# A change to a kernel

A Trainium2 kernel in raw Bass. Each change is traced through the code before it is run; then its result is given, and at the end why.

## The inputs

From the reference program:

~~~python
kernel_name = 'mk_xattn_ffn_d2_seqx_r4_33d37f'
~~~

The reference program's inputs, by name, type and shape:

~~~text
x: float32 [8, 256, 256]
ctx_1024: float32 [8, 256, 256]
L0_xattn_ln1_w: float32 [256]
L0_xattn_ln1_b: float32 [256]
L0_xattn_ln2_w: float32 [256]
L0_xattn_ln2_b: float32 [256]
L0_xattn_Wq: float32 [256, 1024]
L0_xattn_Wkv: float32 [256, 2048]
L0_xattn_Wo: float32 [1024, 256]
L0_ffn_w_router: float32 [16, 256]
L0_ffn_gate_up_proj: float32 [16, 256, 1024]
L0_ffn_down_proj: float32 [16, 512, 256]
L0_ffn_w_gate: float32 [512, 256]
L0_ffn_w_up: float32 [512, 256]
L0_ffn_w_down: float32 [256, 512]
L1_xattn_Wq: float32 [256, 256]
L1_xattn_bq: float32 [256]
L1_xattn_Wk: float32 [256, 256]
L1_xattn_bk: float32 [256]
L1_xattn_Wv: float32 [256, 256]
L1_xattn_bv: float32 [256]
L1_xattn_Wo: float32 [256, 256]
L1_xattn_bo: float32 [256]
L1_ffn_gate_w: float32 [8, 256]
L1_ffn_w_gate: float32 [8, 1024, 256]
L1_ffn_w_up: float32 [8, 1024, 256]
L1_ffn_w_down: float32 [8, 256, 1024]
~~~

## The kernel

This version passes the check below. Parts that the changes do not touch are left out, as marked.

~~~python
import math
from contextlib import ExitStack
import concourse.bass as bass
from concourse import mybir
F32 = mybir.dt.float32
F32R = mybir.dt.float32r
BF16 = mybir.dt.bfloat16
I32 = mybir.dt.int32
U32 = mybir.dt.uint32
ALU = mybir.AluOpType
ACT = mybir.ActivationFunctionType
AX = mybir.AxisListType
P = 128
EPS = 1e-5
# ... lines 15 to 42 left out
def attend_latents(nc, g, io):
    NB, S, D, KC = g.NB, g.S, g.D, g.KC
# ... lines 45 to 50 left out
    with ExitStack() as ctx:
        def sb(name, shape, dt=F32):
            return ctx.enter_context(nc.sbuf_tensor(name, shape, dt))
        def psum(name, shape):
            return ctx.enter_context(nc.psum_tensor(name, shape, F32))
        def sem(name):
            return ctx.enter_context(nc.semaphore(name))
        both, xn = sb("a_both", [P, 4, D]), sb("a_xn", [P, 4, D])
        halved = sb("a_halved", [P, 4, D // 2])
        stats, mv, first_chain = sb("a_stats", [P, 4, 6]), sb("a_mv", [P, 4, 2]), sem("a_first_chain")
        mean, rstd = sb("a_mean", [P, 4]), sb("a_rstd", [P, 4])
        var, tmp, guess = sb("a_var", [P, 4]), sb("a_tmp", [P, 4]), sb("a_guess", [P, 4], I32)
# ... lines 63 to 110 left out
        with nc.Block() as block:
            @block.sync
            def _(sp):
# ... lines 114 to 154 left out
            def _(pool):
                link = Chain(pool, chain)
                def root(n, dst, var, tmp, guess):
                    link(pool.tensor_scalar(guess, var.bitcast(I32), -0.5, float(0x5f3759df), ALU.mult, ALU.add))
                    src = guess.bitcast(F32)
                    for i in range(3):
                        link(pool.tensor_tensor(tmp, src, src, ALU.mult))
                        link(pool.tensor_tensor(tmp, tmp, var, ALU.mult))
                        link(pool.tensor_scalar(tmp, tmp, -0.5, 1.5, ALU.mult, ALU.add))
                        link(pool.tensor_tensor(dst, src, tmp, ALU.mult))
                        src = dst
# ... lines 166 to 172 left out
                def centre(b):
                    link.restart()
                    pool.wait_ge(loaded, 48 * (b + 1))
                    link(pool.tensor_scalar(mean[:, :], total_of(both[:, :, :], halved[:, :, :]), 1.0 / D, None, ALU.mult))
                    wait(pool, inputs_turned, KC * b)
                    link(pool.tensor_tensor(xn[:, :, :], both[:, :, :], mean[:, :].unsqueeze(2).to_broadcast([P, 4, D]), ALU.subtract))
                    link(pool.tensor_tensor(both[:, :, :], xn[:, :, :], xn[:, :, :], ALU.mult))
                def scale(b):
                    sums = total_of(both[:, :, :], halved[:, :, :])
                    pool.tensor_scalar(var[:, 0:2], sums[:, 0:2], 1.0 / D, EPS, ALU.mult, ALU.add)
                    link(pool.tensor_scalar(var[:, 2:4], sums[:, 2:4], (1.0 + EPS) / D, EPS * EPS, ALU.mult, ALU.add))
                    root(4, rstd[:, :], var[:, :], tmp[:, :], guess[:, :])
                    pool.tensor_tensor(xn[:, :, :], xn[:, :, :], rstd[:, :].unsqueeze(2).to_broadcast([P, 4, D]), ALU.mult).then_inc(normed, 1)
                def measure(b):
                    at = bass.ds(2 * b, 2)
                    pool.wait_ge(added, b + 1)
                    link(pool.tensor_copy(done[:, :, :], g.x[:, at, :]))
                    link(pool.tensor_scalar(next_mean[:, :], total_of(done[:, :, :], halved[:, 0:2, :]), 1.0 / D, None, ALU.mult))
                    link(pool.tensor_tensor(done[:, :, :], done[:, :, :], next_mean[:, :].unsqueeze(2).to_broadcast([P, 2, D]), ALU.subtract))
                    link(pool.tensor_tensor(done[:, :, :], done[:, :, :], done[:, :, :], ALU.mult))
                    link(pool.tensor_scalar(next_var[:, :], total_of(done[:, :, :], halved[:, 0:2, :]), 1.0 / D, EPS, ALU.mult, ALU.add))
                    root(2, next_rstd[:, :], next_var[:, :], next_tmp[:, :], next_guess[:, :])
                    pool.tensor_copy(g.mean[:, at], next_mean[:, :])
                    pool.tensor_copy(g.rstd[:, at], next_rstd[:, :])
                def low_kv(b, bp, kc):
                    pool.wait_ge(kvh_set, KC * b + kc + 1)
                    pool.tensor_tensor(kvT_l[bp][:, kc, :], full[:, kc, :], kvT_h[bp][:, kc, :],
                                       ALU.subtract).then_inc(kvl_set, 1)
                def low_o(b, r):
                    pool.wait_ge(oh_set, PAIRS * b + r + 1)
                    pool.tensor_tensor(o_l[:, r, :], o_full[r % 4][:, :], o_h[:, r, :], ALU.subtract).then_inc(ol_set, 1)
                def split_piece(i):
# ... lines 205 to 209 left out
                    else:
                        full_w = raw[i % 2][:, 0:PAIRS * D // 2].rearrange("p (r n) -> p r n", r=PAIRS // 2)
                        rows = slice((i - PIECES) * PAIRS // 2, (i - PIECES + 1) * PAIRS // 2)
# ... lines 213 to 215 left out
                    pool.tensor_tensor(low, full_w, high, ALU.subtract).then_inc(w_ready, 1)
                def step(b, bp, first, last):
                    for r in range(PAIRS):
                        if r in (5, 6) and last < 2:
                            low_kv(b + 1, 1 - bp, r - 5)
                        if r >= 2:
                            low_o(b, r - 2)
# ... lines 223 to 233 stand in the diff
                pool.affine_select(out=g.ident[:, :], in_=g.ident[:, :], compare_op=ALU.not_equal, fill=1.0,
                                   base=0, pattern=[[-1, P]], channel_multiplier=1).then_inc(ident_set, 1)
                for par in range(2):
                    pool.memset(q_l[par][:, :, :].bitcast(F32), 0.0).then_inc(zeroed, 1)
                pool.memset(zeros[:, :], 0.0).then_inc(zeroed, 1)
                split_piece(0)
                for kc in range(KC):
                    low_kv(0, 0, kc)
                for i in range(1, PIECES + OUT_PIECES):
                    split_piece(i)
# ... lines 244 to 250 stand in the diff
                    passes = [(s, m) for (sh, sl), (mh, ml) in pairs for s, m in ((sh, mh), (sh, ml), (sl, mh))]
                    for i, (s, m) in enumerate(passes):
                        ins = pe.matmul(out, s, m, start=(i == 0), stop=(i == len(passes) - 1))
                    return ins
                def project(out, which, r, bp, at):
                    cols = slice(r * P, (r + 1) * P)
                    return threefold(out, [((w_h[:, which, kc, cols], w_l[:, which, kc, cols]),
                                            (kvT_h[bp][:, kc, at], kvT_l[bp][:, kc, at])) for kc in range(KC)])
                def project_q(b, r, bp):
                    project(q_p[:, 0:S], 0, r, bp, slice(S, N)).then_inc(q_done, 1)
                def project_k(b, r, bp, starting):
# ... lines 262 to 264 left out
                    project(k_p[:, :], 1, r, bp, slice(0, N)).then_inc(k_done, 1)
                def project_v(b, group, half, bp, starting):
# ... lines 267 to 272 left out
                    cols = slice(2 * P * group, 2 * P * (group + 1))
                    for c2 in range(2):
                        keys = slice((2 * half + c2) * P, (2 * half + c2 + 1) * P)
# ... lines 276 to 278 left out
                def score(b, r, j):
                    h, rows = j // 2, slice(j % 2 * P, (j % 2 + 1) * P)
# ... lines 281 to 322 left out
                def step(b, bp, first, last):
                    for r in range(PAIRS):
                        prev, nxt = before(b, r, first), after(b, r, bp, last)
# ... lines 326 to 372 left out
            def _(act):
                def high_kv(b, bp, kc):
                    act.wait_ge(filled, KC * b + kc + 1)
                    act.activation(kvT_h[bp][:, kc, :], full[:, kc, :], ACT.Copy).then_inc(kvh_set, 1)
# ... lines 377 to 389 left out
                def set_v(b, group, half):
# ... lines 391 to 393 left out
                    act.activation(v[group % 2][:, 2 * half:2 * half + 2, :], v_p[:, :, :], ACT.Copy).then_inc(v_set, 1)
# ... lines 395 to 401 left out
                def spread(b, r):
# ... lines 403 to 405 left out
                    act.activation(inverses[r % 2][:, :, :, :],
                                   inverse[:, r % 2, :, :].unsqueeze(3).to_broadcast([P, 2, 2, DH]),
                                   ACT.Copy).then_inc(spread_set, 1)
                def set_even(b, r, j):
# ... lines 410 to 412 left out
                    act.activation(probsT[r % 2][j // 2][:, :, 0:P], turned_p[0][:, :, :], ACT.Copy).then_inc(even_set, 1)
                def high_o(b, r):
# ... lines 415 to 417 left out
                    act.activation(o_h[:, r, :], o_full[r % 4][:, :], ACT.Copy).then_inc(oh_set, 1)
                def step(b, bp, first, last):
                    for r in range(PAIRS):
                        prev, nxt = before(b, r, first), after(b, r, bp, last)
# ... lines 422 to 460 left out
            def _(dve):
                def normalise_first():
# ... lines 463 to 472 left out
                    link(dve.tensor_scalar(guess[:, :], var[:, :].bitcast(I32), 1, None, ALU.logical_shift_right))
                    link(dve.tensor_scalar(guess[:, :], guess[:, :], -1, 0x5f3759df, ALU.mult, ALU.add))
                    src = guess[:, :].bitcast(F32)
                    for i in range(3):
                        link(dve.tensor_tensor(tmp[:, :], src, src, ALU.mult))
                        link(dve.tensor_tensor(tmp[:, :], tmp[:, :], var[:, :], ALU.mult))
                        link(dve.tensor_scalar(tmp[:, :], tmp[:, :], -0.5, 1.5, ALU.mult, ALU.add))
                        link(dve.tensor_tensor(rstd[:, :], src, tmp[:, :], ALU.mult))
                        src = rstd[:, :]
                    for t in range(4):
                        ins = dve.tensor_scalar(xn[:, t, :], both[:, t, :], mv[:, t, 0:1], rstd[:, t:t + 1], ALU.subtract, ALU.mult)
                    ins.then_inc(normed, 1)
                def fill(b, kc):
                    dve.wait_ge(inputs_turned, KC * b + kc + 1)
                    wait(dve, kvl_set, KC * (b - 1) + kc + 1)
                    for which in range(2):
                        at = slice(which * S, (which + 1) * S)
# ... lines 490 to 492 left out
                def low_q(b, r):
                    dve.wait_ge(qh_set, PAIRS * b + r + 1)
                    for h, half in enumerate(halves):
                        ins = dve.scalar_tensor_tensor(q_l[r % 2][half, h, :], q_p[half, 0:S], QSCALE,
                                                       q_hh[r % 2][half, h, :], ALU.mult, ALU.subtract)
                    ins.then_inc(ql_set, 1)
                def low_k(b, r):
                    dve.wait_ge(kh_set, PAIRS * b + r + 1)
                    for h, half in enumerate(halves):
                        ins = dve.tensor_tensor(k_hl[r % 2][h][halves[1 - h], :], k_p[half, :],
                                                k_hl[r % 2][h][half, :], ALU.subtract)
                    ins.then_inc(kl_set, 1)
                def maximum(b, r, j):
                    dve.wait_ge(s_done, 4 * (PAIRS * b + r) + j + 1)
                    dve.tensor_reduce(negmax[:, j:j + 1], scores[j % 2][:, :], AX.X, ALU.max,
# ... lines 508 to 513 left out
                def set_odd(b, r, j):
                    s = PAIRS * b + r
                    dve.wait_ge(t_done, 4 * s + j + 1)
                    wait(dve, o_done, s - 1)
                    dve.tensor_copy(probsT[r % 2][j // 2][:, :, P:2 * P], turned_p[1][:, :, :]).then_inc(odd_set, 1)
# ... lines 519 to 528 left out
                    dve.tensor_tensor(rows, rows, sums, ALU.add).then_inc(added, 1)
                def step(b, bp, first, last):
                    for r in range(PAIRS):
                        prev, nxt = before(b, r, first), after(b, r, bp, last)
                        maximum(b, r, 0)
# ... lines 534 to 543 stand in the diff
                        maximum(b, r, 3)
                        if prev:
                            set_out(*prev)
                        set_odd(b, r, 1)
                        if r == 2 and not first:
# ... lines 549 to 551 left out
                dve.memset(g.eps[:, :], EPS)
# ... lines 553 to 561 left out
                set_odd(NB - 1, PAIRS - 1, 3)
                set_out(NB - 1, PAIRS - 1)
                add(NB - 1)
class Norm:
    def __init__(self, ctx, nc, g, name):
        def sb(what, shape, dt):
            return [ctx.enter_context(nc.sbuf_tensor(f"{name}_{what}{i}", shape, dt)) for i in range(2)]
        def sem(what):
            return ctx.enter_context(nc.semaphore(f"{name}_{what}"))
        self.g = g
        NT = g.NT
        def of_tiles(what, shape):
            return ctx.enter_context(nc.sbuf_tensor(f"{name}_{what}", shape, F32))
        self.stats, self.mv = of_tiles("stats", [P, NT, 6]), of_tiles("mv", [P, NT, 2])
        self.std, self.rstd, self.tmp = of_tiles("std", [P, NT]), of_tiles("rstd", [P, NT]), of_tiles("tmp", [P, NT])
# ... lines 577 to 582 left out
    def moments(self, dve, link):
        for t in range(self.g.NT):
            ins = dve.bn_stats(self.stats[:, t, :], self.g.x[:, t, :])
        link(ins)
        for t in range(self.g.NT):
            ins = dve.bn_aggr(self.mv[:, t, :], self.stats[:, t, :])
        ins.then_inc(self.have_var, 1)
        dve.wait_ge(self.have_std, 1)
        inverse_root(dve, link, self.rstd[:, :], self.std[:, :], self.mv[:, :, 1], self.tmp[:, :])
    def root(self, act):
        act.wait_ge(self.have_var, 1)
        act.activation(self.std[:, :], self.mv[:, :, 1], ACT.Sqrt, bias=self.g.eps[:, 0:1]).then_inc(self.have_std, 1)
    def apply(self, dve, b, par):
        wait(dve, self.turned, b - 1)
        for t in range(2):
            ins = dve.tensor_scalar(self.xn[par][:, t, :], self.g.x[:, bass.ds(2 * b + t, 1), :],
                                    self.mv[:, bass.ds(2 * b + t, 1), 0:1], self.rstd[:, bass.ds(2 * b + t, 1)],
                                    ALU.subtract, ALU.mult)
        ins.then_inc(self.normed, 1)
# ... lines 602 to 604 left out
        for kc in range(self.g.KC):
# ... lines 606 to 612 left out
    def take_high(self, act, b, par):
        act.wait_ge(self.filled, b + 1)
        act.activation(self.g.xT_h[:, :, bass.ds(b * self.g.S, self.g.S)], self.full[par][:, :, :],
                       ACT.Copy).then_inc(self.high, 1)
    def take_low(self, pool, b, par):
        at = bass.ds(b * self.g.S, self.g.S)
        pool.wait_ge(self.high, b + 1)
        pool.tensor_tensor(self.g.xT_l[:, :, at], self.full[par][:, :, :], self.g.xT_h[:, :, at],
                           ALU.subtract).then_inc(self.low, 1)
def batches(eng, NB, step):
    def body(i, first, last):
        step(2 * i, 0, first, 1 if last else 0)
        step(2 * i + 1, 1, False, 2 if last else 0)
    unrolled(eng, NB // 2, body)
def run_mixture(nc, g, io):
    NB, S, NT, E, D, KC, F, BLOCKS = g.NB, g.S, g.NT, g.E, g.D, g.KC, g.F, g.BLOCKS
    FC = F // P
    N = 512
    TILES = N // P
    GROUPS = NT // TILES
    EARLY = 4
    AHEAD = 3
    with ExitStack() as ctx:
        def sb(name, shape, dt=F32):
            return ctx.enter_context(nc.sbuf_tensor(name, shape, dt))
        def psum(name, shape):
            return ctx.enter_context(nc.psum_tensor(name, shape, F32))
        def sem(name):
            return ctx.enter_context(nc.semaphore(name))
        top, score = sb("r_top", [P, NT]), sb("r_score", [P, NT])
        order, first = sb("r_order", [P, E]), sb("r_first", [P, NT])
        hot, hot_b = sb("r_hot", [P, NT, E]), sb("r_hot_b", [P, NT, E], BF16)
        before_w, ones_w = sb("r_before_w", [P, P], BF16), sb("r_ones_w", [P, P], BF16)
        within, sums = sb("r_within", [P, NT, E]), [sb(f"r_sums{i}", [P, NT, E]) for i in range(2)]
        tile_sum = sb("r_tile_sum", [P, NT, E])
        padded_i, padded = sb("r_padded_i", [P, E], I32), sb("r_padded", [P, E])
        ends = [sb(f"r_ends{i}", [P, E]) for i in range(2)]
        starts, row = sb("r_starts", [P, E]), sb("r_row", [P, NT])
# ... lines 651 to 654 left out
        hid_h, hid_l = sb("s_hid_h", [P, FC, N], F32R), sb("s_hid_l", [P, FC, N], F32R)
        rows, rowsT = [sb(f"e_rows{i}", [P, D]) for i in range(AHEAD)], [sb(f"e_rowsT{i}", [P, KC, P]) for i in range(2)]
        w_in, w_out = [sb(f"e_w_in{i}", [P, KC, 2 * F]) for i in range(AHEAD)], [sb(f"e_w_out{i}", [P, FC, D]) for i in range(AHEAD)]
        e_silu, e_hidden = [sb(f"e_silu{i}", [P, FC, P]) for i in range(2)], [sb(f"e_hidden{i}", [P, FC, P]) for i in range(2)]
        result = [sb(f"e_result{i}", [P, D]) for i in range(2)]
        stats, mv = sb("g_stats", [P, TILES, 6]), sb("g_mv", [P, TILES, 2])
        var, tmp, guess = sb("g_var", [P, TILES]), sb("g_tmp", [P, TILES]), sb("g_guess", [P, TILES], I32)
# ... lines 662 to 668 stand in the diff
        gate_ps, up_ps = [psum(f"m_gate{i}", [P, N]) for i in range(2)], [psum(f"m_up{i}", [P, N]) for i in range(2)]
# ... lines 670 to 676 stand in the diff
        x_normed, x_turned, x_high, x_low, logits_done = sem("x_normed"), sem("x_turned"), sem("x_high"), sem("x_low"), sem("r_logits_done")
        top_set, score_set, scaled = sem("r_top_set"), sem("r_score_set"), sem("r_scaled")
        row_set, blocks_set, scattered, chain = sem("r_row_set"), sem("r_blocks_set"), sem("r_scattered"), sem("r_chain")
        gated, upped, silu_set, hidden_set = sem("s_gated"), sem("s_upped"), sem("s_silu_set"), sem("s_hidden_set")
        high, low, summed, added = sem("s_high"), sem("s_low"), sem("s_summed"), sem("s_added")
# ... lines 682 to 695 left out
        with nc.Block() as block:
            @block.sync
            def _(sp):
# ... lines 699 to 708 left out
                sp.dma_start(router[:, :, :], io["L0_ffn_w_router_T"].rearrange("(c p) e -> p c e", p=P)).then_inc(r_in, 16)
                sp.wait_ge(sl_set, 4)
                for dst, name in zip(raw, ("Wq", "Wk", "Wv", "Wo")):
                    sp.dma_start(dst, io[f"L1_xattn_{name}_T"].rearrange("(c p) n -> p c n", p=P)).then_inc(raw_in, 16)
                sp.dma_start(g.bias_q[:, :], io["L1_xattn_bq"]).then_inc(raw_in, 16)
                sp.dma_start(g.bias_k[:, :], io["L1_xattn_bk"]).then_inc(raw_in, 16)
                sp.dma_start(g.bias_v[:, :], io["L1_xattn_bv"].partition_broadcast(P)).then_inc(raw_in, 16)
# ... lines 716 to 722 stand in the diff
                    load_rows(j)
                sp.wait_ge(hidden_set, FC * EARLY)
                load_weights(2)
                for j in range(AHEAD, BLOCKS):
# ... lines 727 to 729 left out
            def _(pool):
                for i in range(len(SPLITS)):
                    high_w, low_w, raw_w = SPLITS[i]
                    pool.wait_ge(sh_set, i + 1)
# ... lines 734 to 740 stand in the diff
                          allow_small_or_imprecise_dtypes=True).then_inc(const_set, 1)
                pool.memset(ones_w[:, :], 1.0).then_inc(ones_set, 1)
                pool.wait_ge(ones_set, 1)
                pool.affine_select(out=before_w[:, :], in_=ones_w[:, :], compare_op=ALU.is_gt, fill=0.0,
                                   base=0, pattern=[[1, P]], channel_multiplier=-1).then_inc(const_set, 1)
                pool.wait_ge(row_set, 1)
                for t in range(NT):
# ... lines 748 to 750 left out
                for n, (high_w, low_w) in enumerate(splits):
                    pool.wait_ge(wh_set, n + 1)
                    pool.tensor_tensor(low_w[:, :, :], raw[n], high_w[:, :, :], ALU.subtract).then_inc(wl_set, 1)
# ... lines 754 to 758 left out
                for t in range(NT):
                    if t < TILES * EARLY:
# ... lines 761 to 767 left out
            def _(pe):
                def product(out, i, n, done):
                    grp, c = n // FC, n % FC
                    at = slice(grp * N, (grp + 1) * N)
                    passes = [(w, x, kc) for kc in range(KC)
                              for w, x in ((sw_h, g.xT_h), (sw_h, g.xT_l), (sw_l, g.xT_h))]
                    for k, (w, x, kc) in enumerate(passes):
                        ins = pe.matmul(out[:, :], w[i][:, kc, c * P:(c + 1) * P], x[:, kc, at],
                                        start=(k == 0), stop=(k == len(passes) - 1))
                    ins.then_inc(done, 1)
                def down(grp):
                    pe.wait_ge(low, FC * (grp + 1))
                    wait(pe, added, grp)
                    passes = [(h, w, c) for c in range(FC)
                              for h, w in ((hid_h, sw_h), (hid_h, sw_l), (hid_l, sw_h))]
                    for t in range(TILES):
                        for k, (h, w, c) in enumerate(passes):
                            ins = pe.matmul(sum_ps[t // 2][:, t % 2, :], h[:, c, t * P:(t + 1) * P], w[2][:, c, :],
                                            start=(k == 0), stop=(k == len(passes) - 1))
# ... lines 787 to 791 left out
                        for t in range(2):
                            ins = pe.transpose(small[b % 2][:, kc, t * P:(t + 1) * P],
                                               g.xn[:, 2 * b + t, kc * P:(kc + 1) * P], g.ident[:, :])
                    ins.then_inc(x_turned, 1)
                def find_logits(b):
# ... lines 797 to 806 stand in the diff
                    wait(pe, hidden_set, n - 1)
                    if n % FC == 0 and n // FC * 2 < NB:
                        pe.wait_ge(x_low, 2 * (n // FC) + 2)
                    if n == 0:
                        pe.wait_ge(sl_set, 1)
                    product(gate_ps[n % 2], 0, n, gated)
                    if n < NB // 2:
                        if n == 0:
                            pe.wait_ge(rl_set, 1)
# ... lines 816 to 825 left out
                    if n % FC == 0 and n > first:
                        if n == FC:
                            pe.wait_ge(sl_set, 4)
                            pe.wait_ge(hot_set, 1)
                        down(n // FC - 1)
# ... lines 831 to 841 left out
                def expand(out, j, half, done):
                    for f in range(FC):
# ... lines 844 to 848 left out
                def contract(j):
# ... lines 850 to 852 left out
                    for c in range(FC):
                        ins = pe.matmul(result_ps, e_hidden[j % 2][:, c, :], w_out[j % AHEAD][:, c, :],
                                        start=(c == 0), stop=(c == FC - 1))
# ... lines 856 to 866 left out
                for n in range(FC * EARLY):
                    shared(n, 0)
                    if n == FC:
                        count()
                down(EARLY - 1)
# ... lines 872 to 885 left out
                for n in range(FC * EARLY, FC * GROUPS):
                    shared(n, FC * EARLY)
                if EARLY < GROUPS:
# ... lines 889 to 893 left out
            def _(act):
                def silu_of(n):
                    act.wait_ge(gated, n + 1)
                    wait(act, hidden_set, n - 1)
                    act.activation(silu[n % 2][:, :], gate_ps[n % 2][:, :], ACT.Silu).then_inc(silu_set, 1)
                def high_of(n):
                    act.wait_ge(hidden_set, n + 1)
                    wait(act, summed, n // FC)
                    act.activation(hid_h[:, n % FC, :], hidden[n % 2][:, :], ACT.Copy).then_inc(high, 1)
                def weigh_rows(tiles):
                    for t in tiles:
                        act.activation(g.xn[:, t, :], g.xn[:, t, :], ACT.Copy, scale=score[:, t:t + 1]).then_inc(scaled, 1)
                def take_result(j):
                    act.wait_ge(e_summed, j + 1)
                    wait(act, stored[j % 2], 16 * (j // 2))
                    act.activation(result[j % 2][:, :], result_ps, ACT.Copy).then_inc(result_set, 1)
                def apply(b):
                    grp = b // 2
                    act.wait_ge(rstd_set, grp + 1)
                    wait(act, turned, b - 1)
                    for t in range(2):
                        i = b % 2 * 2 + t
                        ins = act.activation(xn[b % 2][:, t, :], g.x[:, 2 * b + t, :], ACT.Identity,
                                             bias=shift[grp % 2][:, i:i + 1], scale=rstd[grp % 2][:, i:i + 1])
                    ins.then_inc(normed, 1)
                def high_x(b):
                    act.wait_ge(turned, b + 1)
                    act.activation(g.xT_h[:, :, b * S:(b + 1) * S], small[b % 2][:, :, :], ACT.Copy).then_inc(xh_set, 1)
                def high_w(i):
                    act.activation(SPLITS[i][0], SPLITS[i][2], ACT.Copy).then_inc(sh_set, 1)
                def take_high(b):
                    act.wait_ge(x_turned, b + 1)
# ... lines 926 to 932 stand in the diff
                high_w(2)
                high_w(3)
                for n in range(FC * EARLY):
                    silu_of(n)
                    if 2 * n + 2 < NB:
                        take_high(2 * n + 2)
                    if n == 4:
                        act.wait_ge(top_set, 1)
                        act.activation(score[:, :], top[:, :], ACT.Sigmoid).then_inc(score_set, 1)
# ... lines 942 to 946 left out
                    if n in range(4, 8):
                        weigh_rows(range((n - 4) * NT // 4, (n - 3) * NT // 4))
                    elif n >= 8:
                        if n == 8:
                            act.wait_ge(raw_set, 1)
                        if n - 8 < len(splits):
                            act.activation(splits[n - 8][0][:, :, :], raw[n - 8], ACT.Copy).then_inc(wh_set, 1)
# ... lines 954 to 961 left out
                for n in range(FC * EARLY, FC * GROUPS):
                    silu_of(n)
                    high_of(n)
                apply(0)
                apply(1)
                for b in range(NB):
                    high_x(b)
                    if b + 2 < NB:
                        apply(b + 2)
            @block.vector
            def _(dve):
# ... lines 973 to 975 left out
                def along(ap, n):
                    return ap.unsqueeze(2).to_broadcast([P, ap.shape[-1], n])
                def running(bufs, at, n):
                    src, k = 0, 1
                    while k < n:
                        a, b = bufs[src], bufs[1 - src]
                        dve.tensor_copy(at(b, 0, k), at(a, 0, k))
                        link(dve.tensor_tensor(at(b, k, n), at(a, k, n), at(a, 0, n - k), ALU.add))
                        src, k = 1 - src, 2 * k
                    return bufs[src]
                upto, end = sums[(NT - 1).bit_length() % 2], ends[(E - 1).bit_length() % 2]
# ... lines 987 to 995 stand in the diff
                        link(dve.tensor_tensor(hot[:, :, :], hot[:, :, :], along(first[:, :], E), ALU.is_equal))
                        dve.tensor_copy(hot_b[:, :, :], hot[:, :, :]).then_inc(hot_set, 1)
                    elif part == 1:
                        dve.wait_ge(counted, 1)
                        dve.tensor_copy(within[:, :, :], count_ps)
                        dve.tensor_copy(tile_sum[:, :, :], total_ps)
                        link(dve.tensor_copy(sums[0][:, :, :], total_ps))
                        running(sums, lambda a, i, j: a[:, i:j, :], NT)
                    elif part == 2:
                        link(dve.tensor_tensor(within[:, :, :], within[:, :, :], tile_sum[:, :, :], ALU.subtract))
                        link(dve.tensor_tensor(within[:, :, :], within[:, :, :], upto[:, :, :], ALU.add))
                        link(dve.tensor_scalar(padded[:, :], upto[:, NT - 1, :], float(P - 1), None, ALU.add))
                        link(dve.tensor_copy(padded_i[:, :], padded[:, :]))
                        shift_by = P.bit_length() - 1
                        link(dve.tensor_scalar(padded_i[:, :], padded_i[:, :], shift_by, shift_by,
                                               ALU.logical_shift_right, ALU.logical_shift_left))
# ... lines 1012 to 1014 left out
                        link(dve.tensor_tensor(starts[:, :], end[:, :], padded[:, :], ALU.subtract))
                    elif part == 3:
                        link(dve.tensor_tensor(within[:, :, :], within[:, :, :], over(starts[:, :], NT), ALU.add))
                        link(dve.tensor_tensor(within[:, :, :], within[:, :, :], hot[:, :, :], ALU.mult))
                        link(dve.tensor_reduce(row[:, :], within[:, :, :], AX.X, ALU.add))
                        dve.tensor_copy(g.row_of[:, :], row[:, :]).then_inc(row_set, 1)
                    elif part == 4:
                        link(dve.tensor_tensor(past[:, :, :], along(block_start[:, :], E), over(end[:, :], BLOCKS), ALU.is_ge))
                        link(dve.tensor_reduce(block_f[:, :], past[:, :, :], AX.X, ALU.add))
# ... lines 1024 to 1026 left out
                    dve.wait_ge(raw_in, 16 * 8)
                    dve.tensor_scalar(raw[0], raw[0], 1.0 / D ** 0.5, None, ALU.mult)
                    dve.tensor_scalar(g.bias_q[:, :], g.bias_q[:, :], 1.0 / D ** 0.5, None, ALU.mult).then_inc(raw_set, 1)
                def apply(b):
                    for t in range(2 * b, 2 * b + 2):
# ... lines 1032 to 1037 stand in the diff
                    dve.tensor_tensor(g.xT_l[:, :, at], small[b % 2][:, :, :], g.xT_h[:, :, at], ALU.subtract).then_inc(x_low, 1)
                def shared(n):
                    if 2 * n + 2 < NB:
                        take_low(2 * n + 2)
                        if 2 * n + 4 < NB:
                            apply(2 * n + 4)
# ... lines 1044 to 1046 left out
                    dve.tensor_tensor(hidden[n % 2][:, :], up_ps[n % 2][:, :], silu[n % 2][:, :], ALU.mult).then_inc(hidden_set, 1)
                    dve.wait_ge(high, n + 1)
                    dve.tensor_tensor(hid_l[:, n % FC, :], hidden[n % 2][:, :], hid_h[:, n % FC, :],
                                      ALU.subtract).then_inc(low, 1)
                    if 2 * n + 3 < NB:
                        take_low(2 * n + 3)
                        if 2 * n + 5 < NB:
                            apply(2 * n + 5)
                def add(grp):
                    dve.wait_ge(summed, grp + 1)
                    if grp >= EARLY:
                        dve.wait_ge(routed[grp], 16 * TILES)
                    for i in range(2):
                        at = slice(grp * TILES + 2 * i, grp * TILES + 2 * i + 2)
                        ins = dve.tensor_tensor(g.x[:, at, :], g.x[:, at, :], sum_ps[i][:, :, :], ALU.add)
# ... lines 1062 to 1066 left out
                def normalise(grp):
                    if grp < EARLY:
# ... lines 1069 to 1071 left out
                    for t in range(TILES):
                        ins = dve.bn_stats(stats[:, t, :], g.x[:, grp * TILES + t, :])
                    link(ins)
                    for t in range(TILES):
                        ins = dve.bn_aggr(mv[:, t, :], stats[:, t, :])
                    link(ins)
                    link(dve.tensor_scalar(var[:, :], mv[:, :, 1], EPS, None, ALU.add))
                    link(dve.tensor_scalar(guess[:, :], var[:, :].bitcast(I32), 1, None, ALU.logical_shift_right))
                    link(dve.tensor_scalar(guess[:, :], guess[:, :], -1, 0x5f3759df, ALU.mult, ALU.add))
                    wait(dve, normed, 2 * grp - 2)
                    src, dst = guess[:, :].bitcast(F32), rstd[grp % 2][:, :]
                    for _ in range(3):
                        link(dve.tensor_tensor(tmp[:, :], src, src, ALU.mult))
                        link(dve.tensor_tensor(tmp[:, :], tmp[:, :], var[:, :], ALU.mult))
                        link(dve.tensor_scalar(tmp[:, :], tmp[:, :], -0.5, 1.5, ALU.mult, ALU.add))
                        link(dve.tensor_tensor(dst, src, tmp[:, :], ALU.mult))
                        src = dst
                    dve.scalar_tensor_tensor(shift[grp % 2][:, :], mv[:, :, 0], -1.0, dst, ALU.mult, ALU.mult).then_inc(rstd_set, 1)
                def low_x(b):
# ... lines 1091 to 1102 stand in the diff
                        route(n - 3)
                    elif n == 8:
                        scale_queries()
                    if n % FC == 1 and n > FC:
                        add(n // FC - 1)
                add(EARLY - 1)
# ... lines 1109 to 1117 left out
                for n in range(FC * EARLY, FC * GROUPS):
                    shared(n)
                    if n % FC == 1 and n > FC * (EARLY + 1):
                        add(n // FC - 1)
                normalise(0)
                normalise(1)
                for b in range(NB):
                    low_x(b)
                    grp = b // 2 + 2
                    if b % 2 and grp < GROUPS:
                        if grp >= EARLY:
                            add(grp)
                        normalise(grp)
def attend_context(nc, g, io):
    NB, S, D, KC = g.NB, g.S, g.D, g.KC
    HEADS, DH, PAD = 16, 16, 32
    FOUR, STEPS, PER = 4, 8, P // DH
    with ExitStack() as ctx:
        def sb(name, shape, dt=F32):
            return ctx.enter_context(nc.sbuf_tensor(name, shape, dt))
        def psum(name, shape):
            return ctx.enter_context(nc.psum_tensor(name, shape, F32))
        def sem(name):
            return ctx.enter_context(nc.semaphore(name))
# ... lines 1142 to 1171 left out
        with nc.Block() as block:
            @block.sync
            def _(sp):
# ... lines 1175 to 1178 left out
            def _(pool):
# ... lines 1180 to 1185 left out
                def low_ctx(b):
                    pool.wait_ge(ctxh_set, b + 1)
                    pool.tensor_tensor(ctx_l[b % 2][:, :, :], ctx_raw[:, :, :], ctx_h[b % 2][:, :, :],
                                       ALU.subtract).then_inc(ctxl_set, 1)
# ... lines 1190 to 1196 left out
                def low_o(b, m):
                    pool.wait_ge(oh_set, KC * b + m + 1)
                    pool.tensor_tensor(o_l[:, m, :], o_full[m][:, :], o_h[:, m, :], ALU.subtract).then_inc(ol_set, 1)
# ... lines 1200 to 1229 left out
            def _(act):
                def high_ctx(b):
                    act.wait_ge(ctx_in, 16 * b + 16)
                    wait(act, v_done, b - 1)
                    act.activation(ctx_h[b % 2][:, :, :], ctx_raw[:, :, :], ACT.Copy).then_inc(ctxh_set, 1)
# ... lines 1235 to 1256 left out
                def high_o(b, m):
# ... lines 1258 to 1260 left out
                    act.activation(o_h[:, m, :], o_full[m][:, :], ACT.Copy).then_inc(oh_set, 1)
# ... lines 1262 to 1280 left out
            def _(pe):
                def threefold(out, stationary, moving, kcs):
                    passes = [(s, m) for kc in kcs
# ... lines 1284 to 1390 left out
            def _(dve):
# ... lines 1392 to 1431 left out
                dve.tensor_reduce(mask[:, :], bands[:, :].rearrange("p (r e) -> p e r", e=2), AX.X, ALU.add).then_inc(mask_set, 1)
# ... lines 1433 to 1458 left out
def norm_and_gate(nc, g, io):
    NB, S, KC, E = g.NB, g.S, g.KC, g.E2
    with ExitStack() as ctx:
        def sem(name):
            return ctx.enter_context(nc.semaphore(name))
        gate = ctx.enter_context(nc.sbuf_tensor("k_gate", [P, KC, E], F32))
        logit_ps = [ctx.enter_context(nc.psum_tensor(f"k_logit{i}", [P, 2, E], F32)) for i in range(2)]
# ... lines 1466 to 1469 left out
        with nc.Block() as block:
            @block.sync
            def _(sp):
# ... lines 1473 to 1479 left out
            def _(act):
                def take_logits(b, par):
                    act.wait_ge(logit_done, b + 1)
                    act.activation(g.logits2[:, :, bass.ds(b, 1), :].rearrange("p t b e -> p t (b e)"),
                                   logit_ps[par][:, :, :], ACT.Copy).then_inc(logit_set, 1)
                def step(b, par, first, last):
                    act.wait_ge(norm.normed, b + 1)
                    act.activation(g.xn[:, bass.ds(2 * b, 2), :], norm.xn[par][:, :, :], ACT.Copy).then_inc(kept, 1)
# ... lines 1488 to 1493 left out
            def _(pe):
# ... lines 1495 to 1510 left out
            def _(dve):
# ... lines 1512 to 1540 left out
def choose_and_run(nc, g, io):
    NB, S, D, KC, E, SLOTS = g.NB, g.S, g.D, g.KC, g.E2, g.SLOTS
# ... lines 1543 to 1545 left out
    TILES = N // P
    W = 2 * KC * P + D
    RAWS = 4
    with ExitStack() as ctx:
        def sb(name, shape, dt=F32):
            return ctx.enter_context(nc.sbuf_tensor(name, shape, dt))
        def psum(name, shape):
            return ctx.enter_context(nc.psum_tensor(name, shape, F32))
        def sem(name):
            return ctx.enter_context(nc.semaphore(name))
# ... lines 1556 to 1574 left out
        sum_ps = [psum(f"n_sum{i}", [P, 2, D]) for i in range(TILES // 2)]
# ... lines 1576 to 1582 left out
        silu_set, hidden_set, high, low = sem("n_silu_set"), sem("n_hidden_set"), sem("n_high"), sem("n_low")
# ... lines 1584 to 1588 left out
        def along(ap):
            return ap.unsqueeze(2).to_broadcast([P, 2 * NB, E])
        with nc.Block() as block:
            @block.sync
            def _(sp):
# ... lines 1594 to 1598 left out
            def _(pool):
                def low_w(c):
                    pool.wait_ge(wh_set, c + 1)
                    pool.tensor_tensor(w_l[c % RAWS][:, :], raw[c % RAWS][:, :], w_h[c % RAWS][:, :],
                                       ALU.subtract).then_inc(wl_set, 1)
# ... lines 1604 to 1633 left out
            def _(act):
                def high_w(c):
                    act.wait_ge(raw_in[c % RAWS], 16 * (c // RAWS + 1))
                    wait(act, downed, c - RAWS + 1)
                    act.activation(w_h[c % RAWS][:, :], raw[c % RAWS][:, :], ACT.Copy).then_inc(wh_set, 1)
# ... lines 1639 to 1646 left out
                for e in range(E):
                    for m in range(CHUNKS):
                        c = CHUNKS * e + m
                        act.wait_ge(gated, c + 1)
                        wait(act, hidden_set, c - 1)
# ... lines 1652 to 1654 left out
                        act.wait_ge(hidden_set, c + 1)
                        wait(act, downed, c - 1)
                        act.activation(hid_h[m % 2][:, :], hidden[m % 2][:, :], ACT.Copy).then_inc(high, 1)
# ... lines 1658 to 1660 left out
            def _(pe):
# ... lines 1662 to 1670 left out
                def product(out, e, m, at, done):
                    passes = [(w, x, kc) for kc in range(KC)
# ... lines 1673 to 1677 left out
                def down(c):
# ... lines 1679 to 1683 left out
                    for t in range(TILES):
                        of = slice(t * P, (t + 1) * P)
                        passes = ((hid_h, w_h), (hid_h, w_l), (hid_l, w_h))
# ... lines 1687 to 1700 left out
                for e in range(E):
                    pe.wait_ge(xl_set, e + 1)
                    for m in range(CHUNKS):
                        c = CHUNKS * e + m
                        pe.wait_ge(wl_set, c + 1)
                        wait(pe, hidden_set, c - 1)
# ... lines 1707 to 1714 left out
            def _(dve):
# ... lines 1716 to 1732 left out
                dve.tensor_tensor(affinity, by_token, along(inverse[:, :]), ALU.mult).then_inc(ready, 1)
# ... lines 1734 to 1754 left out
                for e in range(E):
                    for m in range(CHUNKS):
# ... lines 1757 to 1760 left out
                        dve.tensor_tensor(hidden[m % 2][:, :], up_ps[m % 2][:, :], silu[m % 2][:, :],
                                          ALU.mult).then_inc(hidden_set, 1)
                        dve.wait_ge(high, c + 1)
                        dve.tensor_tensor(hid_l[m % 2][:, :], hidden[m % 2][:, :], hid_h[m % 2][:, :],
                                          ALU.subtract).then_inc(low, 1)
# ... lines 1766 to 1770 left out
def clear_semaphores(nc):
# ... lines 1772 to 1778 left out
    with nc.Block() as block:
        @block.sync
        def _(sp):
            for first, last in runs:
                sp.sem_clear(range(first, last + 1))
def program(nc, io):
    g = Shared()
    g.NB, g.S, g.D = io["x"].shape
    g.KC, g.NT = g.D // P, g.NB * g.S // P
    g.E, _, two_f = io["L0_ffn_gate_up_proj"].shape
# ... lines 1789 to 1791 left out
    g.I, g.SLOTS = chunks * P, g.S // g.E2 * 2
# ... lines 1793 to 1795 left out
    with ExitStack() as whole:
        def keep(ctx, name, shape, dt=F32):
            return ctx.enter_context(nc.sbuf_tensor(name, shape, dt))
# ... lines 1799 to 1802 left out
        g.mean, g.rstd = keep(whole, "mean", [P, g.NT]), keep(whole, "rstd", [P, g.NT])
# ... lines 1804 to 1870 left out
~~~

## The check

Each version is built for the chip and then run in the instruction-level simulator with its race detector on. The run must end, and the outputs must be finite and agree with the reference within bounds. A version can fail by a data race, a semaphore race, a deadlock, NaN or inf, wrong values, a read of memory that it has not written, or a refusal by the build. The simulator fills memory that was never written with NaN and refuses most reads of bytes that still belong to an earlier tile.

## Change 1, to the kernel above

~~~diff
--- before.py
+++ after.py
@@ -223,11 +223,11 @@
                         elif not first:
                             low_o(b - 1, PAIRS + r - 2)
                         if last < 2:
+                            if r == 1:
+                                centre(b + 1)
                             if r == 2:
-                                centre(b + 1)
-                            if r == 3:
                                 scale(b + 1)
-                        if r == 4 and not first:
+                        if r == 6 and not first:
                             measure(b - 1)
                 pool.memset(g.ident[:, :], 0.0).then_inc(ident_set, 1)
                 pool.wait_ge(ident_set, 1)
@@ -244,7 +244,6 @@
                 batches(pool, NB, step)
                 for r in range(PAIRS - 2, PAIRS):
                     low_o(NB - 1, r)
-                measure(NB - 1)
             @block.tensor
             def _(pe):
                 def threefold(out, pairs):
@@ -534,10 +533,10 @@
                         if prev:
                             invert(*prev)
                         maximum(b, r, 1)
+                        if prev:
+                            set_odd(*prev, 3)
                         if nxt:
                             low_k(*nxt[:2])
-                        if prev:
-                            set_odd(*prev, 3)
                         maximum(b, r, 2)
                         if nxt:
                             low_q(*nxt[:2])
@@ -662,7 +661,7 @@
         rstd, shift = [sb(f"g_rstd{i}", [P, TILES]) for i in range(2)], [sb(f"g_shift{i}", [P, TILES]) for i in range(2)]
         xn = [sb(f"g_xn{i}", [P, 2, D]) for i in range(2)]
         raw = [w[:, i * KC * D:(i + 1) * KC * D].rearrange("p (c n) -> p c n", c=KC) for w in g.spare for i in range(2)]
-        router, router_h, router_l = (sb(f"r_router{i}", [P, KC, E], dt) for i, dt in enumerate((F32, F32R, F32R)))
+        router, router_hl = sb("r_router", [P, KC, E]), sb("r_router_hl", [P, KC, 2, E], F32R)
         SPLITS = [(g.shared_h[i][:, :, :], g.shared_l[i][:, :, :], g.shared_raw[i]) for i in range(2)]
         SPLITS += [(g.shared_h[2][:, 2 * i:2 * i + 2, :], g.shared_l[2][:, 2 * i:2 * i + 2, :], g.shared_raw[2 + i]) for i in range(2)]
         splits = [(g.w_h[i], g.w_l[i]) for i in range(3)] + [(g.out_h, g.out_l)]
@@ -670,7 +669,8 @@
         sum_ps = [psum(f"m_sum{i}", [P, 2, D]) for i in range(2)]
         small = [psum(f"m_small{i}", [P, KC, S]) for i in range(2)]
         count_ps, total_ps = (small[0][:, i, :].rearrange("p (t e) -> p t e", e=E) for i in range(2))
-        logits = sum_ps[1][:, 0, :].rearrange("p (t e) -> p t e", e=E)
+        logit_ps = sum_ps[1][:, :, :].rearrange("p i (t h e) -> p (i t) h e", h=2, e=E)
+        logits = within
         rowsT_ps, result_ps = small[0][:, :, 0:P], small[1][:, 0, :]
         const_set, ones_set, hot_set, counted = sem("r_const_set"), sem("r_ones_set"), sem("r_hot_set"), sem("r_counted")
         r_in, sh_set, sl_set, rh_set, rl_set = sem("r_in"), sem("s_sh_set"), sem("s_sl_set"), sem("r_rh_set"), sem("r_rl_set")
@@ -716,7 +716,7 @@
                 sp.dma_start(g.bias_o[:, :], io["L1_xattn_bo"].partition_broadcast(P)).then_inc(raw_in, 16)
                 sp.wait_ge(blocks_set, 1)
                 load_weights(0)
-                sp.wait_ge(hidden_set, FC * EARLY - 4)
+                sp.wait_ge(hidden_set, FC * EARLY - 2)
                 load_weights(1)
                 sp.wait_ge(scattered, 16 * NT)
                 for j in range(AHEAD):
@@ -734,7 +734,7 @@
                     pool.tensor_tensor(low_w, raw_w, high_w, ALU.subtract).then_inc(sl_set, 1)
                     if i == 1:
                         pool.wait_ge(rh_set, 1)
-                        pool.tensor_tensor(router_l[:, :, :], router[:, :, :], router_h[:, :, :], ALU.subtract).then_inc(rl_set, 1)
+                        pool.tensor_tensor(router_hl[:, :, 1, :], router[:, :, :], router_hl[:, :, 0, :], ALU.subtract).then_inc(rl_set, 1)
                 pool.iota(order[:, :], [[-1, E]], base=E, channel_multiplier=0,
                           allow_small_or_imprecise_dtypes=True).then_inc(const_set, 1)
                 pool.iota(block_start[:, :], [[P, BLOCKS]], base=0, channel_multiplier=0,
@@ -797,10 +797,9 @@
                     pe.wait_ge(x_low, b + 1)
                     for t in range(2 * b, 2 * b + 2):
                         at = slice(t * P, (t + 1) * P)
-                        passes = [(x, w, kc) for kc in range(KC)
-                                  for x, w in ((g.xT_h, router_h), (g.xT_h, router_l), (g.xT_l, router_h))]
-                        for k, (x, w, kc) in enumerate(passes):
-                            ins = pe.matmul(logits[:, t, :], x[:, kc, at], w[:, kc, :], start=(k == 0), stop=(k == len(passes) - 1))
+                        for kc in range(KC):
+                            pe.matmul(logit_ps[:, t, :, :], g.xT_h[:, kc, at], router_hl[:, kc, :, :], start=(kc == 0), stop=False)
+                            ins = pe.matmul(logit_ps[:, t, 0, :], g.xT_l[:, kc, at], router_hl[:, kc, 0, :], start=False, stop=(kc == KC - 1))
                     if b == NB - 1:
                         ins.then_inc(logits_done, 1)
                 def shared(n, first):
@@ -926,7 +925,7 @@
                     act.activation(g.xT_h[:, :, b * S:(b + 1) * S], small[b % 2][:, :, :], ACT.Copy).then_inc(x_high, 1)
                 high_w(0)
                 act.wait_ge(r_in, 16)
-                act.activation(router_h[:, :, :], router[:, :, :], ACT.Copy).then_inc(rh_set, 1)
+                act.activation(router_hl[:, :, 0, :], router[:, :, :], ACT.Copy).then_inc(rh_set, 1)
                 take_high(0)
                 high_w(1)
                 take_high(1)
@@ -987,9 +986,11 @@
                 def route(part):
                     if part == 0:
                         dve.wait_ge(logits_done, 1)
-                        dve.tensor_reduce(top[:, :], logits, AX.X, ALU.max).then_inc(top_set, 1)
+                        dve.tensor_copy(logits[:, :, :], logit_ps[:, :, 1, :])
+                        link(dve.tensor_tensor(logits[:, :, :], logit_ps[:, :, 0, :], logits[:, :, :], ALU.add))
+                        dve.tensor_reduce(top[:, :], logits[:, :, :], AX.X, ALU.max).then_inc(top_set, 1)
                         dve.wait_ge(top_set, 1)
-                        link(dve.tensor_tensor(hot[:, :, :], logits, along(top[:, :], E), ALU.is_equal))
+                        link(dve.tensor_tensor(hot[:, :, :], logits[:, :, :], along(top[:, :], E), ALU.is_equal))
                         dve.wait_ge(const_set, 3)
                         link(dve.tensor_tensor(hot[:, :, :], hot[:, :, :], over(order[:, :], NT), ALU.mult))
                         link(dve.tensor_reduce(first[:, :], hot[:, :, :], AX.X, ALU.max))
@@ -1032,6 +1033,25 @@
                         ins = dve.tensor_scalar(g.xn[:, t, :], g.x[:, t, :], g.mean[:, t:t + 1], g.rstd[:, t:t + 1],
                                                 ALU.subtract, ALU.mult)
                     ins.then_inc(x_normed, 1)
+                def measure_last():
+                    at = slice(NT - 2, NT)
+                    for t in range(2):
+                        ins = dve.bn_stats(stats[:, t, :], g.x[:, NT - 2 + t, :])
+                    link(ins)
+                    for t in range(2):
+                        ins = dve.bn_aggr(mv[:, t, :], stats[:, t, :])
+                    link(ins)
+                    dve.tensor_copy(g.mean[:, at], mv[:, 0:2, 0])
+                    link(dve.tensor_scalar(var[:, 0:2], mv[:, 0:2, 1], EPS, None, ALU.add))
+                    link(dve.tensor_scalar(guess[:, 0:2], var[:, 0:2].bitcast(I32), 1, None, ALU.logical_shift_right))
+                    link(dve.tensor_scalar(guess[:, 0:2], guess[:, 0:2], -1, 0x5f3759df, ALU.mult, ALU.add))
+                    src = guess[:, 0:2].bitcast(F32)
+                    for _ in range(3):
+                        link(dve.tensor_tensor(tmp[:, 0:2], src, src, ALU.mult))
+                        link(dve.tensor_tensor(tmp[:, 0:2], tmp[:, 0:2], var[:, 0:2], ALU.mult))
+                        link(dve.tensor_scalar(tmp[:, 0:2], tmp[:, 0:2], -0.5, 1.5, ALU.mult, ALU.add))
+                        link(dve.tensor_tensor(g.rstd[:, at], src, tmp[:, 0:2], ALU.mult))
+                        src = g.rstd[:, at]
                 def take_low(b):
                     dve.wait_ge(x_high, b + 1)
                     at = slice(b * S, (b + 1) * S)
@@ -1091,12 +1111,12 @@
                     dve.wait_ge(xh_set, b + 1)
                     at = slice(b * S, (b + 1) * S)
                     dve.tensor_tensor(g.xT_l[:, :, at], small[b % 2][:, :, :], g.xT_h[:, :, at], ALU.subtract).then_inc(xl_set, 1)
-                for b in range(2):
+                for b in range(3):
                     apply(b)
                 for b in range(2):
                     take_low(b)
-                for b in range(2, 4):
-                    apply(b)
+                measure_last()
+                apply(3)
                 for n in range(FC * EARLY):
                     shared(n)
                     if n in range(3, 8):
~~~

### Trace

1. Hunks in order.
   - Pool `step` in `attend_latents`: `centre(b + 1)` moves from r=2 to r=1, `scale(b + 1)` from r=3 to r=2, `measure(b - 1)` from r=4 to r=6.
   - After `batches`, `measure(NB - 1)` is removed from Pool.
   - Vector `step`: `set_odd(*prev, 3)` now precedes `low_k(*nxt[:2])`.
   - `router_h` and `router_l` become `router_hl` [P, KC, 2, E] in F32R.
   - `logits` was a PSUM view of `sum_ps[1][:, 0, :]`. Now `logit_ps` views all of `sum_ps[1]` and `logits = within` is SBUF.
   - SP waits for `hidden_set` at FC*EARLY-2 instead of -4.
   - Pool writes the low half of `router_hl`, ScalarE the high half.
   - `find_logits` issues two matmuls per kc in place of three.
   - `route(0)` gains a copy and an add before the reduce.
   - `measure_last()` is added and called, and `apply(2)` moves ahead of `take_low(0)`.

2. Shapes. `small` is [P, KC, S] and its slice `small[0][:, i, :]` is viewed with e=E as NT tiles, so S = NT*E. The old `logits` gave D = NT*E. With one 2 KiB bank for [P, 2, D], D = 256 is consistent, giving KC = 2 and S = 256. `SPLITS` takes `shared_h[2]` in 2 pieces of 2, so FC = 4. `route(n - 3)` begins at n=3, and logits are found for n < NB//2, which fits NB = 8, NT = 16, E = 16. The new view gives i=2 by t = 256/32 = 8, so 16 tiles of [2, 16]. Index i has stride 256 = 8*32, so (i t) merges evenly. The shape agrees with NT.

3. Pool order. Does `centre(b + 1)` at r=1 overwrite something in use? It waits for `loaded` at 48*(b+2), and `wait(pool, inputs_turned, KC * (b + 1))` guards `xn` of batch b. At r=1 Pool has issued at most `low_o(b-1, PAIRS-1)`, which uses neither buffer. `halved` is shared by `centre`, `scale` and `measure`, all on Pool. `measure` ended with linked `root` instructions before its two last copies, so its reads of `halved` are complete before the next `centre`. `measure(b-1)` waits for `added` at b, and Vector adds at r==2 of step b, before r=6. The SP lines that load `both` are left out. No printed line shows a cycle.

4. Vector swap. `set_odd(prev, 3)` waits for `t_done` at 4*s+4. Could PE need `kl_set` of nxt before that transpose? The PE step is left out. In both orders the wait stands between `maximum(b, r, 1)` and `maximum(b, r, 2)`, and `low_k` gives what the next slice's scores need. Nothing printed closes a cycle, but the order of the PE lines cannot be confirmed.

5. Router split. ScalarE writes `router_hl[:, :, 0, :]` and increments `rh_set`. Pool waits `rh_set` 1, reads that half, writes half 1, and increments `rl_set`. PE waits `rl_set` 1 at n=0 before `find_logits`. Both halves are written before the first read, in F32R as the matmul takes them. The moving operand is 2*16 = 32 contiguous columns, well under 512.

6. PSUM bits. For tile t, kc=0: the first matmul has start=True, clears the bank's bits, and writes 32 columns. The second adds xl*wh onto columns 0..15 where bits are set. For kc=1 both add. Tile t+1 then clears the bits of tile t, whose sum is finished, and the data stay. By the Trainium skill's PSUM page `first_mm` clears bits and not data, and `last_mm` has no observable effect, so half 1 never receiving stop=True does no harm on the chip. Total = xh*wh + xl*wh in half 0 and xh*wl in half 1, the same three products as before.

7. Bank `sum_ps[1]` against `down(0)`. PE at n=4 waits `hot_set` 1 before `down(0)`. Vector increments `hot_set` at the end of part 0, after linked instructions that follow both PSUM reads. No collision there. Vector starts reading only after `logits_done`, which is set by the last matmul; matmuls complete in order.

8. The new Vector instructions in `route(0)`:
   `dve.tensor_copy(logits[:, :, :], logit_ps[:, :, 1, :])`
   `link(dve.tensor_tensor(logits[:, :, :], logit_ps[:, :, 0, :], logits[:, :, :], ALU.add))`
   The add has one PSUM input and one SBUF input, so it is legal. Is the read of `logits` ordered after the copy's write? The copy has no `link`, no `then_inc`, and no wait stands between the two. The `link` is around the add, so its wait comes after the add. The copy writes 16*16 = 256 fp32 per partition and the next instruction reads all of them. The Trainium skill's VectorE page says that the drain does not make a same-engine read after write safe, and measured the tail of a tile read stale without a semaphore. So this RAW pair in `within` is unordered.

9. Is this pattern used elsewhere harmlessly? `running` has an unlinked copy of `at(b, 0, k)` beside an add that writes `at(b, k, n)` and reads `a`; they are disjoint, and the link covers both before the next trip. In part 1 the unlinked copies to `within` and `tile_sum` are followed by a linked copy before part 2. The `bn_stats` runs link their last. Even `top` gets `wait_ge(top_set, 1)` before being read. The new pair is the one place where consumer follows producer directly, so the earlier cases do not close this.

10. `logits = within` lifetime. Part 1 overwrites `within` from `count_ps` after the linked `is_equal` that read it. That closes.

11. `measure_last`. `g.x` of tiles 14, 15 was written by `add(NB - 1)` in the earlier block. Each dependent step is linked, `guess` uses the integer form that `normalise` uses, and `g.mean[:, at]` reads `mv` after its link. The last `g.rstd` write is linked before `apply(3)`, and `apply(7)` comes at shared(1), so mean and rstd of tiles 14 and 15 exist by then. `stats`, `mv`, `var` have TILES = 4 slots, with 2 used. `normalise` comes much later on the same queue.

12. `apply(2)` before `take_low(0)` waits on nothing from PE, since `g.xn` has a slot per tile. SP's wait at 14 is at most 16, reached by `hidden_set`. Neither blocks.

13. Weighing. The unordered write and read of `within` in `route(0)` exists on every schedule, since no semaphore lies between the copy and the add. The unseen PE order in step 4 is only a possibility. The forecast is that the race detector stops the run at the add that reads `logits`.

Verdict before the run: it fails with a data race (chance of passing: 6 in 100).

### Result

The version failed with a data race.

~~~text
RaceCondition: Single-core race (core 0)
READ(r_within) without proper synchronization with prior op WRITE(r_within) which is DVE instruction #954, but this READ is only synchronized with DVE instructions through #952.
Prior Instruction I-12579 : DVE TensorCopy wait:S[r_logits_done]>=1 out=[dt.float32@r_within_set:[[256, 128], [1, 256]]] in=[dt.float32@m_sum1_set+16:[[512, 128], [32, 16], [1, 16]]] 
Current Instruction I-12580 : DVE TensorTensor out=[dt.float32@r_within_set:[[256, 128], [1, 256]]] in=[dt.float32@m_sum1_set:[[512, 128], [32, 16], [1, 16]], dt.float32@r_within_set:[[256, 128], [1, 256]]] op=AluOpType.add  update:S[r_chain]++1
~~~

## Trying a fix

Step 8 of the trace found this fault: I-12579 is the unlinked `dve.tensor_copy` into `within` (instruction #954), I-12580 the add that reads `r_within` while synchronised only through #952. The copy needs `link`, so that the add waits on `r_chain`.

~~~diff
--- before.py
+++ after.py
@@ -987,5 +987,5 @@
                     if part == 0:
                         dve.wait_ge(logits_done, 1)
-                        dve.tensor_copy(logits[:, :, :], logit_ps[:, :, 1, :])
+                        link(dve.tensor_copy(logits[:, :, :], logit_ps[:, :, 1, :]))
                         link(dve.tensor_tensor(logits[:, :, :], logit_ps[:, :, 0, :], logits[:, :, :], ALU.add))
                         dve.tensor_reduce(top[:, :], logits[:, :, :], AX.X, ALU.max).then_inc(top_set, 1)
~~~

With `link` the copy increments `r_chain` and Vector waits for it before the add, as the other dependent pairs in `route` do. The chain counts its own links, so one more should shift nothing. The remaining risk is a fault that the race hid: the PE order around `set_odd`, the left-out loads of `both`, or `stop=False` on the half 1 columns of `logit_ps`. None of these shows in the printed lines, so passing is likely. Chance of passing: 80 in 100.

The patched version passed the check.

The run confirms that this unordered pair was the only fault the check finds; the patched version was not run on a chip. The patch cures the fault: the add now waits for the copy, and the change keeps all its parts. That one more link shifts nothing rested on left-out lines, where `Chain` and Vector's `link` are defined; the pass bears it out in the simulator. The forecast's "as the other dependent pairs in `route` do" is too wide: `top` is ordered by `dve.wait_ge(top_set, 1)`, not by `link`. No hunk was tested alone.

## Why change 1 failed

The rule is that a dependent read on Vector needs a semaphore even when the write is by the same engine, unless an explicit drain stands between the two. That a same-engine read after write is not safe by itself comes from the Trainium skill's VectorE page, and the race detector applies the rule. Before the change the logits had no producer on Vector: `route(0)` read them straight from PSUM after `dve.wait_ge(logits_done, 1)`. A chip would be exposed too: the add could read old contents of `within` in place of the xh*wl half, and that could change the chosen expert.

The trace in hindsight. Step 8 decided it, and step 9 set the look-alike unlinked copies apart. Recounted: 16 tiles of 2 by 16 columns fill the 512 fp32 of `sum_ps[1]`, as the strides [32, 16] in the message confirm; `centre(b + 1)` waits for 48*(b+2); SP waits for 14 of 16. Step 4 rested on the left-out PE step, and step 3 on left-out SP lines and on a Vector `add` placed inside left-out lines. The pass of the patched version shows that none of these stops the run in the simulator, nor do the PSUM bits of step 6 or `measure_last` of step 11; no hunk was run alone.

To carry over. When a change adds a Vector instruction that feeds the next one through SBUF, check that the producer itself carries the semaphore step and that the consumer waits for it; a link around the consumer comes too late. Where the reader comes later, a linked Vector instruction between the two also serves, as in `running`.
